# A change to a kernel

A Trainium2 kernel in raw Bass. Each change is traced through the code before it is run; then its result is given, and at the end why.

## The inputs

From the reference program:

~~~python
kernel_name = 'mk_adaln_ffn_d1_seqx_r2_6d2b80'
~~~

The reference program's inputs, by name, type and shape:

~~~text
x: float32 [4, 1024, 1024]
cond_2048: float32 [4, 1024]
L0_cond_W_ih: float32 [1024, 3072]
L0_cond_W_hh: float32 [1024, 3072]
L0_cond_b_ih: float32 [3072]
L0_cond_b_hh: float32 [3072]
L0_ffn_ln_gamma: float32 [1024]
L0_ffn_ln_beta: float32 [1024]
L0_ffn_spline_bases: float32 [64, 16, 16]
L0_ffn_spline_slopes: float32 [64, 16, 16]
L0_ffn_output_scale: float32 [64]
~~~

## The kernel

This version passes the check below. Parts that the changes do not touch are left out, as marked.

~~~python
import concourse.bass as bass
from concourse import mybir
from contextlib import ExitStack
F32 = mybir.dt.float32
F16 = mybir.dt.float16
BF16 = mybir.dt.bfloat16
I32 = mybir.dt.int32
ALU = mybir.AluOpType
ACT = mybir.ActivationFunctionType
AX = mybir.AxisListType
BATCH, SEQ, D = 4, 1024, 1024
P = 128
KB = D // P
# ... lines 14 to 16 left out
SETS = 2
COLS = CHUNKS // SETS * BATCH
# ... lines 19 to 21 left out
QW = 3 * QF
# ... lines 23 to 27 left out
TILES = LEN // 2
W_SCALE, S_SCALE = 1024.0, 256.0
UNSCALE = 1.0 / (W_SCALE * S_SCALE)
TOLERANCE = 2.0 ** -20
# ... lines 32 to 37 stand in the diff
PER_CLUSTER = 8
CLUSTERS = NT // PER_CLUSTER
LN_EPS = 1e-5
BIG = 1e30
# ... lines 42 to 46 left out
KX = 2
# ... lines 48 to 50 left out
BANKS = 8
def input_product(nc, ctx, t, W_ih, W_hh, b_ih, b_hh, xT, gi_dram, slopes, gamma, beta, gamma_t, beta_t,
                  out_scale, sign_dram, x_rows, hs_dram):
    def sb(name, shape, dt=F32):
        return ctx.enter_context(nc.sbuf_tensor(name, shape, dt))
    def sem(name):
        return ctx.enter_context(nc.semaphore(name))
# ... lines 58 to 68 left out
    acc = [ctx.enter_context(nc.psum_tensor(f"acc{i}", [P, CW], F32)) for i in range(BANKS)]
    sign_b = sb("sign_b", [P, D])
    w_loaded = [sem(f"w_loaded{i}") for i in range(2)]
    x_loaded = [sem(f"x_loaded{i}") for i in range(XPARTS)]
    x_hi_ready, x_lo_ready = sem("x_hi_ready"), sem("x_lo_ready")
    w_hi_ready, w_lo_ready = sem("w_hi_ready"), sem("w_lo_ready")
    acc_ready, acc_free = sem("acc_ready"), sem("acc_free")
    gi_stored = [sem(f"gi_stored{i}") for i in range(TB)]
    bias_loaded, bias_ready = sem("bias_loaded"), sem("bias_ready")
    slopes_loaded, slopes_summed, sign_ready = sem("slopes_loaded"), sem("slopes_summed"), sem("sign_ready")
# ... lines 79 to 84 left out
    with nc.Block() as block:
# ... lines 86 to 236 left out
        def _(pe):
            def products(u, e, ks):
                cb, tb = divmod(e, TB)
                for k in ks:
# ... lines 241 to 244 left out
                    last = nc.tensor.matmul(acc[e % BANKS][:], hi, wl, start=False, stop=k == KB - 1)
# ... lines 246 to 251 left out
            for kp in range(XPARTS):
                pe.wait_ge(w_lo_ready, kp + 1)
                pe.wait_ge(x_lo_ready, kp + 1)
                for e in range(TB):
                    last = products(0, e, range(kp * KX, (kp + 1) * KX))
# ... lines 257 to 271 left out
ROW_SCALE, ROW_ID, ROW_EXT, ROW = 2 * SLICE, 2 * SLICE + 1, 2 * SLICE + 2, 2 * SLICE + 4
# ... lines 273 to 278 left out
def recurrence(nc, ctx, t, h0, gi_dram, sums_dram, states_dram, hs_dram, x_rows, y_rows, tables):
    def sb(name, shape, dt=F32):
        return ctx.enter_context(nc.sbuf_tensor(name, shape, dt))
    def pb(name, shape, dt=F32):
        return ctx.enter_context(nc.psum_tensor(name, shape, dt))
    def sem(name):
        return ctx.enter_context(nc.semaphore(name))
# ... lines 286 to 324 left out
    keys = sb("keys", [P, NT])
    best = sb("best", [P, 1])
    hit = sb("hit", [P, NT])
    hit_ids = sb("hit_ids", [P, NT])
    tile_id = sb("tile_id", [P, 1])
    row_f = sb("row_f", [P, 1])
# ... lines 331 to 342 stand in the diff
    rz_sum_ready, hn_ready, rn_ready, n_sum_ready, z_old_ready, new_n_ready, h_ready, turned = (
        set_sems(n) for n in ("rz_sum_ready", "hn_ready", "rn_ready", "n_sum_ready", "z_old_ready", "new_n_ready", "h_ready", "turned"))
    rz_ready, not_z_ready, n_ready, hi_ready, lo_ready = (
# ... lines 346 to 348 left out
    curves_loaded, split_step = sem("curves_loaded"), sem("split_step")
    h0_loaded, start_shifted, start_step, gap_step, gap_ready, gap_summed, pass_judged, first_judged = (
        sem(n) for n in ("h0_loaded", "start_shifted", "start_step", "gap_step", "gap_ready", "gap_summed",
                         "pass_judged", "first_judged"))
    y_begun, y_added, h_tok_loaded, sum_ready, mean_ready, square_ready, var_ready, rstd_ready, shift_ready = (
        sem(n) for n in ("y_begun", "y_added", "h_tok_loaded", "sum_ready", "mean_ready", "square_ready", "var_ready",
                         "rstd_ready", "shift_ready"))
    xhat_ready, scaled_ready, signed_ready, signs_ready, hit_ready, tile_id_ready, hit_turned, hit_t_ready, affine_ready = (
        sem(n) for n in ("xhat_ready", "scaled_ready", "signed_ready", "signs_ready", "hit_ready", "tile_id_ready", "hit_turned",
# ... lines 358 to 364 stand in the diff
        return p * TILES + i + WARM // 2
    def steps_to(it, u):
        return it * 2 + (u + 1)
    def from_diffs(it):
        return it * 2 - pair_of(0, DIFF_TILE) * 2
    def one(i):
        return slice(i, i + 1) if isinstance(i, int) else bass.ds(i, 1)
    def flat(ap):
        return ap.rearrange("p j f -> p (j f)")
    def passes(eng, body):
        body(0, True)
        eng.wait_ge(pass_judged, 1)
        eng.sem_inc(wait_carrier, 1)
        with eng.If(eng.value_load(flag[0:1, 0:1], min_val=0, max_val=P) > 0):
            with eng.Fori(1, CHUNKS + 1) as p:
                with eng.If(eng.value_load(flag[0:1, 0:1], min_val=0, max_val=P) > 0):
                    body(p, False)
                    eng.wait_ge(pass_judged, p + 1)
                    eng.sem_inc(wait_carrier, 1)
    with nc.Block() as block:
        def pe_products(s, w, state, first, closing):
            for bank, a, b in ((rz_bank[s], 0, RZ), (n_bank[s], RZ, QW)):
                for j in range(JB):
                    for q in range(QUARTERS):
                        last = nc.tensor.matmul(bank[q * COLS:(q + 1) * COLS, 0:b - a], state[:, s, j], w[:, j, q * QW + a:q * QW + b],
                                                start=first and j == 0, stop=closing and j == JB - 1, skip_group_check=True)
                if closing:
                    last.then_inc((rz_done if a == 0 else n_done)[s], 1)
        def pe_step(pe, it, u, seeds, mode=FULL):
# ... lines 394 to 404 left out
        def pe_run(pe, it, u, seeds, mode=FULL, after=(None, None)):
            for s in pe_step(pe, it, u, seeds, mode):
                if after[s]:
                    after[s]()
        def pe_turn(pe, T):
# ... lines 410 to 420 stand in the diff
            pe.sem_inc(hit_turned, 1)
            with pe.Fori(0, WARM_HEADS // 2) as it:
                for u in range(2):
                    pe_run(pe, it, u, 1, HEADS)
            with pe.Fori(WARM_HEADS // 2, WARM // 2) as it:
                for u in range(2):
                    pe_run(pe, it, u, 1)
            def one_pass(p, first):
                seeds = p + 2
# ... lines 430 to 456 stand in the diff
            act.wait_ge(rz_sum_ready[s], n)
            nc.scalar.activation(rz[:, s], sums[:, s, 0:RZ], ACT.Sigmoid).then_inc(rz_ready[s], 1)
# ... lines 459 to 472 left out
        def act_diff(act, it, u, s):
            act.wait_ge(hi_ready[s], steps_to(it, u) + 2)
            nc.scalar.activation(rz[:, s, 0:QF], flat(hi[:, s]), ACT.Square,
                                 accum_out=diff_norm2[:, s, bass.ds(from_diffs(it) + (u + 1), 1)]).then_inc(diff_seen[s], 1)
# ... lines 477 to 491 left out
        def act_hit(act, T, tile):
            act.wait_ge(hit_turned, T + 1)
            nc.scalar.activation(hits_t[:, one(tile)].rearrange("t o p -> t (o p)"), hit_bank[0:NT, 0:P], ACT.Copy)\
              .then_inc(hit_t_ready, 1)
# ... lines 496 to 518 left out
                def tile(i, modes, routed):
                    it, T = pair_of(p, i), p * TILES + i
                    act_step(act, it, 0, 0, turns, modes[0], after_tanh=(lambda: act_signs(act, T - 1)) if routed else None)
                    if first and modes[0] == DIFFS:
                        act_diff(act, it, 0, 0)
                    act_step(act, it, 0, 1, turns, modes[0], after_tanh=lambda: act_sum(act, T))
                    if first and modes[0] == DIFFS:
                        act_diff(act, it, 0, 1)
                    act_step(act, it, 1, 0, turns, modes[1], after_tanh=lambda: act_squares(act, T))
                    if first and modes[1] != FULL:
                        act_diff(act, it, 1, 0)
                    act_step(act, it, 1, 1, turns, modes[1], after_gates=(lambda: act_hit(act, T - 1, i - 2)) if routed else None,
                             after_tanh=lambda: act_normalise(act, T, i - 1))
                    if first and modes[1] != FULL:
                        act_diff(act, it, 1, 1)
# ... lines 534 to 549 left out
        def dve_step(dve, it, u, s, seeds, mode=FULL):
# ... lines 551 to 584 left out
            if mode in (DIFFS, LAST):
                dve.wait_ge(turned[s], n + (seeds - 1))
# ... lines 587 to 589 left out
                nc.vector.scalar_tensor_tensor(out=flat(hi[:, s]), in0=flat(h_turned[:, s]), scalar=S_SCALE, in1=warm_state[:, s, u],
                                               op0=ALU.mult, op1=ALU.subtract).then_inc(hi_ready[s], 1)
            elif mode != HEADS:
                dve_low(dve, s, n + seeds)
        def dve_low(dve, s, n):
            dve.wait_ge(hi_ready[s], n)
            nc.vector.scalar_tensor_tensor(out=lo[:, s], in0=h_turned[:, s], scalar=S_SCALE, in1=hi[:, s],
                                           op0=ALU.mult, op1=ALU.subtract).then_inc(lo_ready[s], 1)
        def dve_signed(dve, T):
            dve.wait_ge(xhat_ready, T)
            nc.vector.tensor_tensor(signed[:], xhat[:], t["gamma_s"][:], ALU.mult).then_inc(scaled_ready, 1)
            dve.wait_ge(scaled_ready, T)
            nc.vector.tensor_tensor(signed[:], signed[:], t["beta_s"][:], ALU.add).then_inc(signed_ready, 1)
        def dve_route(dve, T):
            def step(ins, done):
                done[0] += 1
                ins.then_inc(route_step, 1)
                dve.wait_ge(route_step, T * ROUTE_STEPS + (done[0] - ROUTE_STEPS))
                return done[0]
# ... lines 609 to 611 left out
            done = [0]
            step(nc.vector.tensor_reduce(scores[:], signs[:].rearrange("p (t j) -> p t j", j=SLICE), AX.X, ALU.add), done)
            step(nc.vector.scalar_tensor_tensor(out=tkeys[:], in0=scores[:], scalar=float(TILE_UNIT), in1=t["tile_ramp"][:],
                                                op0=ALU.mult, op1=ALU.add), done)
            step(nc.vector.tensor_reduce(csums[:], by_cluster(tkeys), AX.X, ALU.add), done)
            step(nc.vector.scalar_tensor_tensor(
                out=by_cluster(keys), in0=csums[:].rearrange("p (c o) -> p c o", o=1).broadcast_to([P, CLUSTERS, PER_CLUSTER]),
                scalar=float(CLUSTER_UNIT), in1=by_cluster(tkeys), op0=ALU.mult, op1=ALU.add), done)
            assert step(nc.vector.tensor_reduce(best[:], keys[:], AX.X, ALU.max), done) == ROUTE_STEPS
            dve.wait_ge(hit_kept, T)
            dve.wait_ge(hit_turned, T)
# ... lines 623 to 628 stand in the diff
                for u in range(2):
                    dve.sem_inc(h_stored[s][u], 64)
            with dve.Fori(0, WARM_HEADS // 2) as it:
# ... lines 632 to 634 left out
            for s in range(SETS):
                dve_low(dve, s, WARM_HEADS + 1)
                dve.sem_inc(lo_ready[s], WARM_HEADS)
# ... lines 638 to 642 left out
            def begin(p, first):
                last = steps_to(pair_of(p, -1), 1)
                for s in range(SETS):
                    dve.wait_ge(lo_ready[s], last + (p + 1))
# ... lines 647 to 659 left out
                for s in range(SETS):
                    dve.wait_ge(turned[s], last + (p + 1))
                    dve_low(dve, s, last + (p + 2))
            def one_pass(p, first):
                seeds = p + 2
                begin(p, first)
# ... lines 666 to 685 stand in the diff
                        dve.sem_inc(lo_ready[s], WARM_FULL + 1)
                T = p * TILES + TILES
                last = steps_to(pair_of(p, TILES - 1), 1)
                for s in range(SETS):
# ... lines 690 to 695 stand in the diff
                dve.wait_ge(gap_step, p * 2 + 1)
                nc.vector.tensor_reduce(gap[:], gap_all[:], AX.XY, ALU.max, apply_absolute_value=True).then_inc(gap_step, 1)
                dve.wait_ge(gap_step, p * 2 + 2)
                if first:
# ... lines 700 to 702 left out
                    nc.vector.tensor_tensor(diff_both[:], diff_norm2[:, 0], diff_norm2[:, 1], ALU.add).then_inc(first_judged, 1)
                    dve.wait_ge(first_judged, 2)
                    nc.vector.tensor_reduce(diff_worst[:], diff_both[:], AX.X, ALU.max).then_inc(first_judged, 1)
# ... lines 706 to 708 left out
                else:
                    nc.vector.tensor_scalar(gap_over[:], gap[:], TOLERANCE, None, ALU.is_gt).then_inc(gap_ready, 1)
# ... lines 711 to 717 stand in the diff
            pool.sem_inc(wait_carrier, 1)
            nc.gpsimd.tensor_scalar(var_eps[:], square_sum[:], 1.0 / D, LN_EPS, ALU.mult, ALU.add).then_inc(var_ready, 1)
            pool.wait_ge(var_ready, T)
            nc.gpsimd.tensor_tensor(rstd[:, one(tile)], var_eps[:], t["neg_half"][:], ALU.pow).then_inc(rstd_ready, 1)
            pool.wait_ge(rstd_ready, T)
            nc.gpsimd.tensor_tensor(shift[:, one(tile)], neg_mean[:], rstd[:, one(tile)], ALU.mult).then_inc(shift_ready, 1)
        def pool_add(pool, T, tile):
            pool.wait_ge(h_tok_loaded, T * 16)
            pool.wait_ge(y_begun, T * 16)
            pool.sem_inc(wait_carrier, 1)
            pool.dma_start(y_rows[one(tile)].rearrange("o p f -> p (o f)"), h_tok[:], accum_op=ALU.add).then_inc(y_added, 16)
        def pool_keep(pool, T, tile):
            pool.wait_ge(tile_id_ready, T)
            nc.gpsimd.tensor_tensor(row_f[:], tile_id[:], t["token_row"][:, one(tile)], ALU.add).then_inc(row_known, 1)
            pool.wait_ge(row_known, T * 2 - 1)
            pool.sem_inc(wait_carrier, 1)
            nc.gpsimd.tensor_copy(row_now[:], row_f[:]).then_inc(row_known, 1)
            nc.gpsimd.tensor_copy(t["row_i"][:, one(tile)], row_f[:])
            nc.gpsimd.tensor_copy(hits[:, one(tile)].rearrange("p o t -> p (o t)"), hit[:]).then_inc(hit_kept, 1)
            pool.wait_ge(row_known, T * 2)
            pool.wait_ge(pick_kept, T)
            pool.sem_inc(wait_carrier, 1)
            pool.indirect_dma_start(out=pick_now[:], out_offset=None,
                                    in_=hs_dram.rearrange("i p (t j) -> (i p t) j", j=SLICE),
                                    in_offset=bass.IndirectOffsetOnAxis(ap=row_now[:, 0:1], axis=0)).then_inc(picked, 16)
        def pool_pick(pool, T, tile):
            pool.wait_ge(picked, T * 16)
            pool.sem_inc(wait_carrier, 1)
            nc.gpsimd.tensor_copy(t["picks"][:, one(tile)].rearrange("p o j -> p (o j)"), pick_now[:]).then_inc(pick_kept, 1)
        @block.gpsimd
        def _(pool):
            pool.sem_inc(hit_kept, 1)
            pool.sem_inc(pick_kept, 1)
            with pool.Fori(0, WARM_HEADS // 2) as it:
                for u in range(2):
                    for s in range(SETS):
                        pool.wait_ge(rz_ready[s], steps_to(it, u))
                        nc.gpsimd.tensor_tensor(z_old[:, s], rz[:, s, QF:RZ], h[:, s, 1 - u], ALU.mult).then_inc(z_old_ready[s], 1)
            done = [0]
            def step(ins):
                done[0] += 1
                ins.then_inc(split_step, 1)
                pool.wait_ge(split_step, done[0])
# ... lines 761 to 763 left out
            def row_step(ins):
# ... lines 765 to 770 left out
                def tile(i, kept):
                    T = p * TILES + i
                    pool_add(pool, T, i - 1)
                    if kept:
                        pool_keep(pool, T - 1, i - 2)
                    pool_scale(pool, T, i - 1)
                    if kept:
                        pool_pick(pool, T - 1, i - 2)
# ... lines 779 to 802 left out
        def load_sums(sp, pos, s, u):
            sp.dma_start(gi[:, s, u], sums_dram[bass.ds(pos - DIFF_FROM, 1), s].rearrange("o p f -> p (o f)")).then_inc(gi_loaded[s][u], 64)
# ... lines 805 to 809 left out
        def store_h(sp, it, tile, s, u):
            sp.wait_ge(h_ready[s], steps_to(it, u))
            sp.sem_inc(wait_carrier, 1)
            at = (u * SETS + s) * COLS
# ... lines 814 to 816 left out
        def load_h_tok(sp, T, tile):
            for s in range(SETS):
                for u in range(2):
                    sp.wait_ge(h_stored[s][u], T * 64 + 64)
                    sp.sem_inc(wait_carrier, 1)
            sp.wait_ge(y_added, T * 16 - 16)
            sp.sem_inc(wait_carrier, 1)
            sp.wait_ge(xhat_ready, T - 1)
            sp.sem_inc(wait_carrier, 1)
            sp.dma_start(h_tok[:], hs_dram[bass.ds(tile, 1)].rearrange("o p f -> p (o f)")).then_inc(h_tok_loaded, 16)
        def shift_starts(sp, it):
            sp.wait_ge(h_ready[1], steps_to(it, 1))
            sp.sem_inc(wait_carrier, 1)
# ... lines 830 to 836 left out
        def _(sp):
            for s in range(SETS):
                sp.sem_inc(sums_stored[s], 16)
                sp.sem_inc(state_stored[s], 16)
# ... lines 841 to 847 stand in the diff
                for u in range(2):
                    for s in range(SETS):
# ... lines 850 to 853 left out
            with sp.Fori(WARM_HEADS // 2, WARM // 2 - 1) as it:
# ... lines 855 to 860 left out
            def one_pass(p, first):
# ... lines 862 to 888 left out
                def next_diffs(i):
                    def load(s, u):
                        load_sums(sp, i * 2 + (2 + u), s, u)
                        sp.wait_ge(hi_ready[s], steps_to(pair_of(0, i), u) + 2)
                        sp.sem_inc(wait_carrier, 1)
                        load_state(sp, i * 2 + (2 + u), s, u)
                    return load
                def rows(i, load):
                    def after(s, u):
# ... lines 898 to 910 left out
                shift_starts(sp, pair_of(p, TILES - 1))
                sp.wait_ge(y_added, p * (TILES * 16) + TILES * 16)
                sp.sem_inc(wait_carrier, 1)
            passes(sp, one_pass)
def spline(nc, ctx, t, y_slices):
    def sb(name, shape, dt=F32):
# ... lines 917 to 931 stand in the diff
    span = sb("span", [P, TILES])
    span_eps = sb("span_eps", [P, TILES])
    rspan = sb("rspan", [P, TILES])
    off = sb("off", [P, TILES, SLICE])
    u_raw = sb("u_raw", [P, TILES, SLICE])
    u_clip = sb("u_clip", [P, TILES, SLICE])
    u_grid = sb("u_grid", [P, TILES, SLICE])
    near_i = sb("near_i", [P, TILES, SLICE], I32)
# ... lines 940 to 990 stand in the diff
            def step(ins):
# ... lines 992 to 1033 stand in the diff
                step(nc.vector.tensor_scalar(u_grid[:, s], u_clip[:, s], float(GRID), None, ALU.mult))
# ... lines 1035 to 1090 stand in the diff
    with nc.Block() as block:
        @block.gpsimd
        def _(pool):
            nc.gpsimd.memset(t["ident"][:], 0.0).then_inc(made, 1)
            pool.wait_ge(made, 1)
            nc.gpsimd.affine_select(out=t["ident"][:], in_=t["ident"][:], compare_op=ALU.not_equal, fill=1.0, base=0,
                                    pattern=[[-1, P]], channel_multiplier=1)
            nc.gpsimd.memset(t["ones"][:], 1.0)
            nc.gpsimd.memset(t["neg_half"][:], -0.5)
# ... lines 1100 to 1107 stand in the diff
            nc.gpsimd.iota(t["rows"][:, ROW_ID:ROW_ID + 1], pattern=[[0, 1]], base=0, channel_multiplier=1,
                           allow_small_or_imprecise_dtypes=True)
def program(nc, xT, x_rows, h0, W_ih, W_hh, b_ih, b_hh, gamma, beta, gamma_t, beta_t, slopes, tables, out_scale, y):
# ... lines 1111 to 1114 left out
    sign_dram = nc.dram_tensor("sign_scratch", [NT, SLICE], F32, kind="Internal").ap()
    with ExitStack() as ctx:
        shapes = {
            "w_hi": ([P, KB, 3 * D], F16), "w_lo": ([P, KB, 3 * D], F16),
            "h": ([P, SETS, 2, QF], F32), "hi": ([P, SETS, JB, COLS], F16),
# ... lines 1120 to 1126 stand in the diff
        t["const_made"] = ctx.enter_context(nc.semaphore("const_made"))
        constants(nc, t)
        with ExitStack() as phase:
            input_product(nc, phase, t, W_ih, W_hh, b_ih, b_hh, xT, gi_dram, slopes, gamma, beta, gamma_t, beta_t,
                          out_scale, sign_dram, x_rows, hs_dram)
        t["picks"] = ctx.enter_context(nc.sbuf_tensor("picks", [P, TILES, SLICE], F32))
        t["rstd"] = ctx.enter_context(nc.sbuf_tensor("rstd", [P, TILES], F32))
        t["shift"] = ctx.enter_context(nc.sbuf_tensor("shift", [P, TILES], F32))
# ... lines 1135 to 1141 stand in the diff
            recurrence(nc, phase, t, h0, gi_dram, sums_dram, states_dram, hs_dram, x_rows,
                       y.rearrange("(i p) f -> i p f", p=P), tables)
        with ExitStack() as phase:
            spline(nc, phase, t, y.rearrange("r (t j) -> (r t) j", j=SLICE))
def kernel(x, cond_2048, L0_cond_W_ih, L0_cond_W_hh, L0_cond_b_ih, L0_cond_b_hh, L0_ffn_ln_gamma, L0_ffn_ln_beta,
           L0_ffn_spline_bases, L0_ffn_spline_slopes, L0_ffn_output_scale):
# ... lines 1148 to 1150 left out
    def lay(a):
        return np.ascontiguousarray(a)
# ... lines 1153 to 1158 left out
    arrays = {
        "xT": lay(steps.transpose(5, 3, 4, 2, 1, 0).reshape(D, TOKENS)),
        "x_rows": lay(steps.transpose(3, 4, 2, 1, 0, 5).reshape(TILES, P, D)),
        "h0": lay(np.asarray(cond_2048).reshape(BATCH, QUARTERS, QF).transpose(1, 0, 2)),
        "W_ih": lay(by_quarter(L0_cond_W_ih)), "W_hh": lay(w_hh),
        "b_ih": lay(by_quarter(L0_cond_b_ih)), "b_hh": lay(by_quarter(L0_cond_b_hh)),
        "gamma": lay(np.asarray(L0_ffn_ln_gamma).reshape(1, D)), "beta": lay(np.asarray(L0_ffn_ln_beta).reshape(1, D)),
# ... lines 1166 to 1173 stand in the diff
    args = [nc.dram_tensor(f"in_{n}", a.shape, mybir.dt.from_np(a.dtype), kind="ExternalInput").ap() for n, a in arrays.items()]
    y = nc.dram_tensor("y", (TOKENS, D), F32, kind="ExternalOutput").ap()
    program(nc, *args, y)
    got = run_bass_kernel_spmd(nc, [{f"in_{n}": a for n, a in arrays.items()}], core_ids=[0]).results[0]["y"]
    got = np.asarray(got).reshape(TILES, 2, SETS, CHUNKS // SETS, BATCH, D)
    return lay(got.transpose(4, 3, 2, 0, 1, 5).reshape(BATCH, SEQ, D))
~~~

## The check

Each version is built for the chip and then run in the instruction-level simulator with its race detector on. The run must end, and the outputs must be finite and agree with the reference within bounds. A version can fail by a data race, a semaphore race, a deadlock, NaN or inf, wrong values, a read of memory that it has not written, or a refusal by the build. The simulator fills memory that was never written with NaN and refuses most reads of bytes that still belong to an earlier tile. The race detector takes semaphore waits and drains, with what follows from them, as order. Queue order serves between TensorE's matmuls and transposes, except in the row-tile case below; on another engine it does not order a compute instruction's write after an earlier compute instruction's read, whatever the distance. It also counts as data races, when nothing orders them, two engines on one PSUM bank and 32-partition quadrant, reads included; two matmuls from different row tiles of one tiling mode into one bank and quadrant; and two Pool instructions in which different Q7 cores both read or both write the same 16 partitions, the cores being counted from each operand's start partition. A wait on an engine's compute instruction covers its earlier compute instructions. Most reads of SBUF or PSUM bytes last written under another tensor's name are refused, padding included.

## Change 1, to the kernel above

~~~diff
--- before.py
+++ after.py
@@ -32,6 +32,10 @@
 DIFF_BOUND = 2.0 ** -8
 DIFF_FROM = LEN - WARM_FULL
 DIFF_TILE = DIFF_FROM // 2
+EARLY = DIFF_TILE - 4
+ENDS_TILES = ((0, EARLY), (EARLY, TILES - 2), (TILES - 2, TILES))
+ENDS_STEPS = 15
+ENDS_MOST = max(b - a for a, b in ENDS_TILES)
 NT = 64
 SLICE = D // NT
 GRID = 16
@@ -331,12 +335,18 @@
     pick_now = sb("pick_now", [P, SLICE])
     row_now = sb("row_now", [P, 1], I32)
     affine_left = sb("affine_left", [NT, 2, 2 * SLICE])
+    normal = sb("normal", [P, ENDS_MOST, SLICE])
+    tok_ends = sb("tok_ends", [P, 2, ENDS_MOST])
+    miss = sb("miss", [P, ENDS_MOST, NT])
+    ends_hit = sb("ends_hit", [P, ENDS_MOST, NT])
+    batch_ends = sb("batch_ends", [P, 2, NT])
     curves, *curves_left = (a[0:NT, 0:2 * SLICE * GRID] for a in (xhat, signed, h_tok))
     rstd, shift, hits, hits_t = t["rstd"], t["shift"], t["hits"], t["hits_t"]
     rz_bank = [pb(f"rz_bank{s}", [P, 512]) for s in range(SETS)]
     n_bank = [pb(f"n_bank{s}", [P, 512]) for s in range(SETS)]
     hit_bank = pb("hit_bank", [P, 512])
     misc_bank = pb("misc_bank", [P, 512])
+    affine = pb("affine", [P, TILES, 2 * SLICE])
     gi_loaded, gi_n_loaded, warm_state_loaded, h_stored = (
         slot_sems(n) for n in ("gi_loaded", "gi_n_loaded", "warm_state_loaded", "h_stored"))
     rz_done, n_done = set_sems("rz_done"), set_sems("n_done")
@@ -358,7 +368,7 @@
                          "hit_t_ready", "affine_ready"))
     wait_carrier = sem("wait_carrier2")
     row_known, hit_kept, picked, pick_kept = (sem(n) for n in ("row_known", "hit_kept", "picked", "pick_kept"))
-    route_step, rows_split = sem("route_step"), sem("rows_split")
+    route_step, rows_split, ends_step = sem("route_step"), sem("rows_split"), sem("ends_step")
     ROUTE_STEPS = 5
     FULL, HEADS, KEPT, DIFFS, LAST = range(5)
     def pair_of(p, i):
@@ -410,11 +420,13 @@
             pe.wait_ge(hit_ready, T)
             pe.sem_inc(wait_carrier, 1)
             nc.tensor.transpose(hit_bank[0:NT, 0:P], hit[:], t["ident"][:]).then_inc(hit_turned, 1)
-        def pe_affine(pe, tiles):
-            for i in tiles:
+        def pe_affine(pe, p, batch):
+            a, b = ENDS_TILES[batch]
+            pe.wait_ge(hit_t_ready, p * TILES + b)
+            pe.sem_inc(wait_carrier, 1)
+            for i in range(a, b):
                 for part in range(3):
-                    last = nc.tensor.matmul(t["affine"][:, i], hits_t[:, i], t["affine_parts"][:, part],
-                                            start=part == 0, stop=part == 2)
+                    last = nc.tensor.matmul(affine[:, i], hits_t[:, i], t["affine_parts"][:, part], start=part == 0, stop=part == 2)
             last.then_inc(affine_ready, 1)
         @block.tensor
         def _(pe):
@@ -430,27 +442,28 @@
                 with pe.Fori(0, 2) as i:
                     for u in range(2):
                         pe_run(pe, pair_of(p, i), u, seeds)
-                with pe.Fori(2, DIFF_TILE if first else TILES) as i:
-                    pe_run(pe, pair_of(p, i), 0, seeds)
+                def tile(i, ends=None):
+                    pe_run(pe, pair_of(p, i), 0, seeds, after=(ends, None))
                     pe_run(pe, pair_of(p, i), 1, seeds, after=(None, lambda: pe_turn(pe, p * TILES + i - 1)))
+                with pe.Fori(2, DIFF_TILE - 2 if first else TILES) as i:
+                    tile(i)
                 if first:
+                    pe.wait_ge(rows_split, 5)
+                    tile(DIFF_TILE - 2, lambda: pe_affine(pe, 0, 0))
+                    tile(DIFF_TILE - 1)
                     with pe.Fori(DIFF_TILE, TILES) as i:
                         pe_run(pe, pair_of(0, i), 0, seeds, DIFFS)
                         pe_run(pe, pair_of(0, i), 1, seeds, DIFFS, after=(None, lambda: pe_turn(pe, i - 1)))
+                else:
+                    pe_affine(pe, p, 0)
                 T = p * TILES + TILES
+                pe_affine(pe, p, 1)
                 pe_turn(pe, T - 1)
                 pe.wait_ge(gap_ready, p + 1)
                 nc.tensor.matmul(misc_bank[:, 64:65], t["ones"][:], gap_over[:], start=True, stop=True)\
                   .then_inc(gap_summed, 1)
-                if first:
-                    pe.wait_ge(rows_split, 5)
-                pe.wait_ge(hit_t_ready, T - 1)
-                pe.sem_inc(wait_carrier, 1)
-                pe_affine(pe, range(TILES - 1))
                 pe_turn(pe, T)
-                pe.wait_ge(hit_t_ready, T)
-                pe.sem_inc(wait_carrier, 1)
-                pe_affine(pe, (TILES - 1,))
+                pe_affine(pe, p, 2)
             passes(pe, one_pass)
         def act_step(act, it, u, s, turns, mode=FULL, after_gates=None, after_tanh=None):
             n = steps_to(it, u)
@@ -623,6 +636,43 @@
             nc.vector.tensor_scalar(hit[:], keys[:], best[:], None, ALU.is_equal).then_inc(hit_ready, 1)
             nc.vector.scalar_tensor_tensor(out=hit_ids[:], in0=keys[:], scalar=best[:], in1=t["tile_ids"][:],
                                            op0=ALU.is_equal, op1=ALU.mult, accum_out=tile_id[:]).then_inc(tile_id_ready, 1)
+        def dve_ends(dve, p, batch, part):
+            a, b = ENDS_TILES[batch]
+            n = b - a
+            done = p * (len(ENDS_TILES) * ENDS_STEPS) + batch * ENDS_STEPS
+            def step(k, ins):
+                ins.then_inc(ends_step, 1)
+                dve.wait_ge(ends_step, done + k)
+            def of_slice(ap):
+                return ap.rearrange("p (i o) -> p i o", o=1).broadcast_to([P, n, SLICE])
+            def of_experts(ap):
+                return ap.rearrange("p (i o) -> p i o", o=1).broadcast_to([P, n, NT])
+            scaled, records = normal[:, 0:n], t["records"][:, a:b]
+            low, high = tok_ends[:, 0, 0:n], tok_ends[:, 1, 0:n]
+            hit_ends, by_expert = ends_hit[:, 0:n], ends_hit[:, 0:n].rearrange("p i t -> p t i")
+            if part == 0:
+                dve.wait_ge(pick_kept, p * TILES + (b + 1))
+                dve.sem_inc(wait_carrier, 1)
+                step(1, nc.vector.tensor_tensor(scaled, t["picks"][:, a:b], of_slice(rstd[:, a:b]), ALU.mult))
+                step(2, nc.vector.tensor_tensor(scaled, scaled, of_slice(shift[:, a:b]), ALU.add))
+                dve.wait_ge(affine_ready, p * len(ENDS_TILES) + (batch + 1))
+                dve.sem_inc(wait_carrier, 1)
+                step(3, nc.vector.tensor_tensor(scaled, scaled, affine[:, a:b, 0:SLICE], ALU.mult))
+                step(4, nc.vector.tensor_tensor(records, scaled, affine[:, a:b, SLICE:2 * SLICE], ALU.add))
+                step(5, nc.vector.tensor_reduce(low, records, AX.X, ALU.min))
+                step(6, nc.vector.tensor_reduce(high, records, AX.X, ALU.max))
+            elif part == 1:
+                step(7, nc.vector.tensor_scalar(miss[:, 0:n], hits[:, a:b], 0.0, BIG, ALU.is_equal, ALU.mult))
+                step(8, nc.vector.tensor_tensor(hit_ends, hits[:, a:b], of_experts(low), ALU.mult))
+                step(9, nc.vector.tensor_tensor(hit_ends, hit_ends, miss[:, 0:n], ALU.add))
+            elif part == 2:
+                step(10, nc.vector.tensor_reduce(batch_ends[:, 0], by_expert, AX.X, ALU.min))
+                step(11, nc.vector.tensor_tensor(t["ends"][:, 0], batch_ends[:, 0], t["ends"][:, 0] if batch else batch_ends[:, 0], ALU.min))
+                step(12, nc.vector.tensor_tensor(hit_ends, hits[:, a:b], of_experts(high), ALU.mult))
+            else:
+                step(13, nc.vector.tensor_tensor(hit_ends, hit_ends, miss[:, 0:n], ALU.subtract))
+                step(14, nc.vector.tensor_reduce(batch_ends[:, 1], by_expert, AX.X, ALU.max))
+                step(15, nc.vector.tensor_tensor(t["ends"][:, 1], batch_ends[:, 1], t["ends"][:, 1] if batch else batch_ends[:, 1], ALU.max))
         @block.vector
         def _(dve):
             for s in range(SETS):
@@ -666,20 +716,25 @@
                 for u in range(2):
                     for s in range(SETS):
                         dve_step(dve, pair_of(p, 0), u, s, seeds)
-                def tile(i, modes, routed):
+                def tile(i, modes, routed, ends=None):
                     it, T = pair_of(p, i), p * TILES + i
                     dve_step(dve, it, 0, 0, seeds, modes[0])
+                    if ends is not None:
+                        dve_ends(dve, 0, 0, ends)
                     dve_step(dve, it, 0, 1, seeds, modes[0])
                     if routed:
                         dve_route(dve, T - 1)
                     dve_step(dve, it, 1, 0, seeds, modes[1])
+                    if ends is not None:
+                        dve_ends(dve, 0, 0, ends + 1)
                     dve_step(dve, it, 1, 1, seeds, modes[1])
                     dve_signed(dve, T)
                 tile(1, (FULL, FULL), False)
-                with dve.Fori(2, DIFF_TILE - 1 if first else TILES) as i:
+                with dve.Fori(2, DIFF_TILE - 2 if first else TILES) as i:
                     tile(i, (FULL, FULL), True)
                 if first:
-                    tile(DIFF_TILE - 1, (FULL, LAST), True)
+                    tile(DIFF_TILE - 2, (FULL, FULL), True, 0)
+                    tile(DIFF_TILE - 1, (FULL, LAST), True, 2)
                     with dve.Fori(DIFF_TILE, TILES) as i:
                         tile(i, (DIFFS, DIFFS), True)
                     for s in range(SETS):
@@ -690,6 +745,10 @@
                     dve.wait_ge(h_ready[s], last)
                 nc.vector.tensor_copy(next_start[:, 1], h[:, 0, 1]).then_inc(start_step, 1)
                 dve_route(dve, T - 1)
+                if not first:
+                    for part in range(4):
+                        dve_ends(dve, p, 0, part)
+                dve_ends(dve, p, 1, 0)
                 dve.wait_ge(start_step, p + 2)
                 dve.wait_ge(start_shifted, p * 64 + 128)
                 nc.vector.tensor_tensor(gap_all[:], next_start[:], h_start[:], ALU.subtract).then_inc(gap_step, 1)
@@ -711,7 +770,12 @@
                 dve.wait_ge(gap_summed, p + 1)
                 nc.vector.tensor_copy(flag[:], misc_bank[0:1, 64:65]).then_inc(pass_judged, 1)
                 dve_signed(dve, T)
+                dve_ends(dve, p, 1, 1)
                 dve_route(dve, T)
+                dve_ends(dve, p, 1, 2)
+                dve_ends(dve, p, 1, 3)
+                for part in range(4):
+                    dve_ends(dve, p, 2, part)
             passes(dve, one_pass)
         def pool_scale(pool, T, tile):
             pool.wait_ge(square_ready, T)
@@ -841,7 +905,7 @@
             for u in range(2):
                 for s in range(SETS):
                     load_gi(sp, LEN - WARM + u, s, u)
-            sp.dma_start(curves, tables.rearrange("t a f -> t (a f)")).then_inc(curves_loaded, 16)
+            sp.dma_start(curves, tables[:]).then_inc(curves_loaded, 16)
             for q in range(QUARTERS):
                 sp.dma_start(next_start[q * COLS:q * COLS + BATCH, 0], h0[q]).then_inc(h0_loaded, 16)
             with sp.Fori(0, WARM_HEADS // 2) as it:
@@ -917,15 +981,8 @@
         return ctx.enter_context(nc.sbuf_tensor(name, shape, dt))
     def sem(name):
         return ctx.enter_context(nc.semaphore(name))
-    rows, hits, hits_t, curve_parts, row_i = t["rows"], t["hits"], t["hits_t"], t["curve_parts"], t["row_i"]
-    records = sb("records", [P, TILES, SLICE])
-    centred = sb("centred", [P, TILES, SLICE])
-    scaled = sb("scaled", [P, TILES, SLICE])
-    tok_ends = sb("tok_ends", [P, 2, TILES])
-    miss = sb("miss", [P, TILES, NT])
-    ends_hit = sb("ends_hit", [P, 2, TILES, NT])
-    ends = sb("ends", [P, 2, NT])
-    ends_ready = sem("ends_ready")
+    rows, hits_t, curve_parts, row_i, records = t["rows"], t["hits_t"], t["curve_parts"], t["row_i"], t["records"]
+    HALVES = tuple(1 << k for k in reversed(range(GRID.bit_length() - 1)))
     row_parts = sb("row_parts", [NT, 3, 4], BF16)
     row_left = sb("row_left", [NT, 2, 4])
     per_tok = sb("per_tok", [P, TILES, 4])
@@ -940,51 +997,54 @@
     near = sb("near", [P, TILES, SLICE])
     above = sb("above", [P, TILES, SLICE])
     cell = sb("cell", [P, TILES, SLICE])
+    cell_i = sb("cell_i", [P, TILES, SLICE], I32)
+    in_upper = sb("in_upper", [P, len(HALVES), TILES, SLICE], I32)
     local = sb("local", [P, TILES, SLICE])
-    RING = 8
-    cell_off = sb("cell_off", [P, RING, SLICE, GRID])
-    chosen = sb("chosen", [P, 3, 2, SLICE, GRID])
-    curve = sb("curve", [P, TILES, 2, SLICE])
     rise = sb("rise", [P, TILES, SLICE])
     value = sb("value", [P, TILES, SLICE])
     delta = sb("delta", [P, TILES, SLICE])
-    tok_bank = [ctx.enter_context(nc.psum_tensor(f"tok_bank{i}", [P, 512], F32)) for i in range(2)]
-    turn_bank = tok_bank[1]
-    curve_bank = ctx.enter_context(nc.psum_tensor("curve_bank", [P, 4, 512], F32))
-    TILE_SETS = ((0, 4), (4, 12), (12, 20), (20, 28), (28, 32))
-    ADD_LAG = 8
-    ext_turned, row_step, rows_split, tok_ready, tok_used, curve_ready, curve_used, cell_ready = (
-        sem(n) for n in ("ext_turned", "row_step", "rows_split", "tok_ready", "tok_used", "curve_ready", "curve_used", "cell_ready"))
-    math_step, cells_known, summed, delta_ready, added = (
-        sem(n) for n in ("math_step", "cells_known", "summed", "delta_ready", "added"))
+    GROUPS, at = [], 0
+    while at < TILES:
+        GROUPS.append((at, min(at + (3 if len(GROUPS) % 2 else 4), TILES)))
+        at = GROUPS[-1][1]
+    CELLS = ((0, 4), (4, 18), (18, TILES))
+    tok_bank = ctx.enter_context(nc.psum_tensor("tok_bank", [P, 512], F32))
+    turn_bank = tok_bank[0:NT, 4 * TILES:4 * TILES + 2 * P]
+    curve_bank = ctx.enter_context(nc.psum_tensor("curve_bank", [P, 7, 512], F32))
+    ends_turned, row_step, rows_split, tok_ready, tok_known, curve_ready, curve_used = (
+        sem(n) for n in ("ends_turned", "row_step", "rows_split2", "tok_ready", "tok_known", "curve_ready", "curve_used"))
+    math_step, delta_ready, added = (sem(n) for n in ("math_step", "delta_ready", "added"))
+    def curves_of(g):
+        a, b = GROUPS[g]
+        first = 4 * (g % 2)
+        return curve_bank[:, first:first + b - a].rearrange("p i (j c g) -> p (i j) c g", c=2, g=GRID)
     with nc.Block() as block:
         @block.tensor
         def _(pe):
-            pe.wait_ge(ends_ready, 1)
             for e in range(2):
-                ins = nc.tensor.transpose(turn_bank[0:NT, e * P:(e + 1) * P], ends[:, e], t["ident"][:])
-            ins.then_inc(ext_turned, 1)
-            pe.wait_ge(rows_split, 1)
-            def per_token(n):
-                a, b = TILE_SETS[n]
-                if n >= 2:
-                    pe.wait_ge(tok_used, n - 1)
+                ins = nc.tensor.transpose(turn_bank[:, e * P:(e + 1) * P], t["ends"][:, e], t["ident"][:])
+            ins.then_inc(ends_turned, 1)
+            def curves(g):
+                if g >= 2:
+                    pe.wait_ge(curve_used, g - 1)
+                a, b = GROUPS[g]
                 for i in range(a, b):
                     for part in range(3):
-                        ins = nc.tensor.matmul(tok_bank[n % 2][:, (i - a) * 4:(i - a + 1) * 4], hits_t[:, i], row_parts[:, part],
+                        ins = nc.tensor.matmul(curve_bank[:, 4 * (g % 2) + i - a], hits_t[:, i], curve_parts[:, part],
+                                               start=part == 0, stop=part == 2)
+                ins.then_inc(curve_ready, 1)
+            def per_token(a, b):
+                for i in range(a, b):
+                    for part in range(3):
+                        ins = nc.tensor.matmul(tok_bank[:, i * 4:(i + 1) * 4], hits_t[:, i], row_parts[:, part],
                                                start=part == 0, stop=part == 2)
                 ins.then_inc(tok_ready, 1)
-            per_token(0)
-            for n, (a, b) in enumerate(TILE_SETS):
-                if n + 1 < len(TILE_SETS):
-                    per_token(n + 1)
-                for i in range(a, b):
-                    if i >= 4:
-                        pe.wait_ge(curve_used, i - 3)
-                    for part in range(3):
-                        ins = nc.tensor.matmul(curve_bank[:, i % 4], hits_t[:, i], curve_parts[:, part],
-                                               start=part == 0, stop=part == 2)
-                    ins.then_inc(curve_ready, 1)
+            curves(0)
+            pe.wait_ge(rows_split, 1)
+            for a, b in CELLS:
+                per_token(a, b)
+            for g in range(1, len(GROUPS)):
+                curves(g)
         @block.vector
         def _(dve):
             done = [0]
@@ -992,42 +1052,22 @@
                 done[0] += 1
                 ins.then_inc(math_step, 1)
                 dve.wait_ge(math_step, done[0])
-            def of_token(ap):
-                return ap.rearrange("p (i o) -> p i o", o=1).broadcast_to([P, TILES, SLICE])
-            def of_tile(ap):
-                return ap.rearrange("p (i o) -> p i o", o=1).broadcast_to([P, TILES, NT])
-            gamma, beta = t["affine"][:, :, 0:SLICE], t["affine"][:, :, SLICE:2 * SLICE]
-            nc.vector.tensor_scalar(miss[:], hits[:], 0.0, BIG, ALU.is_equal, ALU.mult)
-            step(nc.vector.tensor_tensor(centred[:], t["picks"][:], of_token(t["rstd"][:]), ALU.mult))
-            step(nc.vector.tensor_tensor(centred[:], centred[:], of_token(t["shift"][:]), ALU.add))
-            step(nc.vector.tensor_tensor(scaled[:], centred[:], gamma, ALU.mult))
-            step(nc.vector.tensor_tensor(records[:], scaled[:], beta, ALU.add))
-            step(nc.vector.tensor_reduce(tok_ends[:, 0], records[:], AX.X, ALU.min))
-            step(nc.vector.tensor_tensor(ends_hit[:, 0], hits[:], of_tile(tok_ends[:, 0]), ALU.mult))
-            step(nc.vector.tensor_tensor(ends_hit[:, 0], ends_hit[:, 0], miss[:], ALU.add))
-            step(nc.vector.tensor_reduce(ends[:, 0], ends_hit[:, 0].rearrange("p i t -> p t i"), AX.X, ALU.min))
-            step(nc.vector.tensor_reduce(tok_ends[:, 1], records[:], AX.X, ALU.max))
-            step(nc.vector.tensor_tensor(ends_hit[:, 1], hits[:], of_tile(tok_ends[:, 1]), ALU.mult))
-            step(nc.vector.tensor_tensor(ends_hit[:, 1], ends_hit[:, 1], miss[:], ALU.subtract))
-            nc.vector.tensor_reduce(ends[:, 1], ends_hit[:, 1].rearrange("p i t -> p t i"), AX.X, ALU.max).then_inc(ends_ready, 1)
-            dve.wait_ge(ext_turned, 1)
-            step(nc.vector.tensor_reduce(rows[:, ROW_EXT:ROW_EXT + 1], turn_bank[0:NT, 0:P], AX.X, ALU.min))
-            step(nc.vector.tensor_reduce(rows[:, ROW_EXT + 1:ROW], turn_bank[0:NT, P:2 * P], AX.X, ALU.max))
+            dve.wait_ge(ends_turned, 1)
+            step(nc.vector.tensor_reduce(rows[:, ROW_EXT:ROW_EXT + 1], turn_bank[:, 0:P], AX.X, ALU.min))
+            step(nc.vector.tensor_reduce(rows[:, ROW_EXT + 1:ROW], turn_bank[:, P:2 * P], AX.X, ALU.max))
             split_exactly(nc.vector, dve, [row_parts[:, i] for i in range(3)], [row_left[:, i] for i in range(2)],
                           rows[:, ROW_SCALE:ROW], step).then_inc(rows_split, 1)
             def wide(ap):
                 return ap.rearrange("p (i o) -> p i o", o=1).broadcast_to([P, ap.shape[1], SLICE])
             def cells(n):
-                a, b = TILE_SETS[n]
+                a, b = CELLS[n]
                 s = slice(a, b)
                 scale, tile_id, low, high = (per_tok[:, s, f] for f in range(4))
                 dve.wait_ge(tok_ready, n + 1)
-                nc.vector.tensor_copy(per_tok[:, s], tok_bank[n % 2][:, 0:4 * (b - a)].rearrange("p (i f) -> p i f", f=4))\
-                  .then_inc(tok_used, 1)
-                dve.wait_ge(tok_used, n + 1)
+                step(nc.vector.tensor_copy(per_tok[:, s], tok_bank[:, 4 * a:4 * b].rearrange("p (i f) -> p i f", f=4)))
                 step(nc.vector.tensor_tensor(span[:, s], high, low, ALU.subtract))
                 step(nc.vector.tensor_scalar(span_eps[:, s], span[:, s], 1e-8, None, ALU.add))
-                step(nc.vector.tensor_tensor(off[:, s], records[:, s, 0:SLICE], wide(low), ALU.subtract))
+                step(nc.vector.tensor_tensor(off[:, s], records[:, s], wide(low), ALU.subtract))
                 step(nc.vector.reciprocal(rspan[:, s], span_eps[:, s]))
                 step(nc.vector.tensor_tensor(u_raw[:, s], off[:, s], wide(rspan[:, s]), ALU.mult))
                 step(nc.vector.tensor_scalar(u_clip[:, s], u_raw[:, s], 0.0, 1.0 - 1e-6, ALU.max, ALU.min))
@@ -1035,56 +1075,37 @@
                 step(nc.vector.tensor_copy(near_i[:, s], u_grid[:, s]))
                 step(nc.vector.tensor_copy(near[:, s], near_i[:, s]))
                 step(nc.vector.tensor_tensor(above[:, s], near[:, s], u_grid[:, s], ALU.is_gt))
-                nc.vector.tensor_tensor(cell[:, s], near[:, s], above[:, s], ALU.subtract).then_inc(cells_known, 1)
-                dve.wait_ge(cells_known, n + 1)
+                step(nc.vector.tensor_tensor(cell[:, s], near[:, s], above[:, s], ALU.subtract))
+                step(nc.vector.tensor_copy(cell_i[:, s], cell[:, s]))
+                for k, half in enumerate(HALVES):
+                    nc.vector.tensor_scalar(in_upper[:, k, s], cell_i[:, s], half, None, ALU.bitwise_and)
                 step(nc.vector.tensor_tensor(local[:, s], u_grid[:, s], cell[:, s], ALU.subtract))
-            def choose(i):
-                dve.wait_ge(cell_ready, i + 1)
-                dve.wait_ge(curve_ready, i + 1)
-                away = cell_off[:, i % RING].rearrange("p j g -> p (j g)").rearrange("p (o f) -> p o f", o=1)
-                nc.vector.scalar_tensor_tensor(
-                    out=chosen[:, i % 3].rearrange("p a j g -> p a (j g)"), in0=away.broadcast_to([P, 2, SLICE * GRID]),
-                    scalar=0.0, in1=curve_bank[:, i % 4].rearrange("p (a f) -> p a f", a=2), op0=ALU.is_equal, op1=ALU.mult)\
-                  .then_inc(curve_used, 1)
-            cells(0)
-            choose(0)
-            for n, (a, b) in enumerate(TILE_SETS):
-                if n + 1 < len(TILE_SETS):
-                    cells(n + 1)
-                for i in range(a, b):
-                    if i >= 2:
-                        dve.wait_ge(summed, i - 1)
-                    if i + 1 < TILES:
-                        choose(i + 1)
-                    dve.wait_ge(curve_used, i + 1)
-                    nc.vector.tensor_reduce(curve[:, i], chosen[:, i % 3], AX.X, ALU.add).then_inc(summed, 1)
-                dve.wait_ge(summed, b)
+            def choose(g):
+                a, b = GROUPS[g]
                 s = slice(a, b)
-                step(nc.vector.tensor_tensor(rise[:, s], curve[:, s, 1], local[:, s], ALU.mult))
-                step(nc.vector.tensor_tensor(value[:, s], curve[:, s, 0], rise[:, s], ALU.add))
+                curve = curves_of(g)
+                dve.wait_ge(curve_ready, g + 1)
+                for k, half in enumerate(HALVES):
+                    upper = in_upper[:, k, s].rearrange("p i j -> p (i j)").rearrange("p (m c g) -> p m c g", c=1, g=1)
+                    step(nc.vector.copy_predicated(curve[:, :, :, 0:half], upper.broadcast_to([P, (b - a) * SLICE, 2, half]),
+                                                   curve[:, :, :, half:2 * half]))
+                base, slope = (curve[:, :, c, 0].rearrange("p (i j) -> p i j", j=SLICE) for c in range(2))
+                step(nc.vector.tensor_tensor(rise[:, s], slope, local[:, s], ALU.mult))
+                nc.vector.tensor_tensor(value[:, s], base, rise[:, s], ALU.add).then_inc(curve_used, 1)
+                dve.wait_ge(curve_used, g + 1)
                 nc.vector.tensor_tensor(delta[:, s], value[:, s], wide(per_tok[:, s, 0]), ALU.mult).then_inc(delta_ready, 1)
+            for n, (a, b) in enumerate(CELLS):
+                cells(n)
+                for g, (first, last) in enumerate(GROUPS):
+                    if a <= first < b:
+                        choose(g)
         @block.gpsimd
         def _(pool):
-            def add(i):
-                for n, (a, b) in enumerate(TILE_SETS):
-                    if i == a:
-                        pool.wait_ge(delta_ready, n + 1)
-                pool.indirect_dma_start(out=y_slices[:], out_offset=bass.IndirectOffsetOnAxis(ap=row_i[:, i:i + 1], axis=0),
-                                        in_=delta[:, i], in_offset=None, compute_op=ALU.add).then_inc(added, 16)
-            for i in range(TILES):
-                for n, (a, b) in enumerate(TILE_SETS):
-                    if i == a:
-                        pool.wait_ge(cells_known, n + 1)
-                if i >= RING:
-                    pool.wait_ge(curve_used, i - RING + 1)
-                nc.gpsimd.tensor_tensor(
-                    cell_off[:, i % RING], cell[:, i].rearrange("p (j o) -> p j o", o=1).broadcast_to([P, SLICE, GRID]),
-                    t["grid_ramp"][:].rearrange("p (o g) -> p o g", o=1).broadcast_to([P, SLICE, GRID]), ALU.subtract)\
-                  .then_inc(cell_ready, 1)
-                if i >= ADD_LAG:
-                    add(i - ADD_LAG)
-            for i in range(TILES - ADD_LAG, TILES):
-                add(i)
+            for g, (a, b) in enumerate(GROUPS):
+                pool.wait_ge(delta_ready, g + 1)
+                for i in range(a, b):
+                    pool.indirect_dma_start(out=y_slices[:], out_offset=bass.IndirectOffsetOnAxis(ap=row_i[:, i:i + 1], axis=0),
+                                            in_=delta[:, i], in_offset=None, compute_op=ALU.add).then_inc(added, 16)
             pool.wait_ge(added, 16 * TILES)
 def constants(nc, t):
     made = t["const_made"]
@@ -1100,8 +1121,6 @@
             nc.gpsimd.iota(t["tile_ramp"][:], pattern=[[-1, CLUSTERS], [-PER_CLUSTER, PER_CLUSTER]], base=TILE_UNIT - 1, channel_multiplier=0,
                            allow_small_or_imprecise_dtypes=True)
             nc.gpsimd.iota(t["tile_ids"][:], pattern=[[1, NT]], base=0, channel_multiplier=0,
-                           allow_small_or_imprecise_dtypes=True)
-            nc.gpsimd.iota(t["grid_ramp"][:], pattern=[[1, GRID]], base=0, channel_multiplier=0,
                            allow_small_or_imprecise_dtypes=True)
             nc.gpsimd.iota(t["token_row"][:], pattern=[[P * NT, TILES]], base=0, channel_multiplier=NT,
                            allow_small_or_imprecise_dtypes=True)
@@ -1120,7 +1139,7 @@
             "flag": ([1, 1], I32), "bias_hn": ([P, QF], F32),
             "gamma_s": ([P, D], F32), "beta_s": ([P, D], F32),
             "ident": ([P, P], F32), "ones": ([P, P], F32), "neg_half": ([P, 1], F32),
-            "tile_ramp": ([P, NT], F32), "tile_ids": ([P, NT], F32), "grid_ramp": ([P, GRID], F32),
+            "tile_ramp": ([P, NT], F32), "tile_ids": ([P, NT], F32),
             "token_row": ([P, TILES], F32), "rows": ([NT, ROW], F32),
         }
         t = {n: ctx.enter_context(nc.sbuf_tensor(n, s, d)) for n, (s, d) in shapes.items()}
@@ -1135,7 +1154,8 @@
         t["row_i"] = ctx.enter_context(nc.sbuf_tensor("row_i", [P, TILES], I32))
         t["affine_parts"] = ctx.enter_context(nc.sbuf_tensor("affine_parts", [NT, 3, 2 * SLICE], BF16))
         t["hits"] = ctx.enter_context(nc.sbuf_tensor("hits", [P, TILES, NT], BF16))
-        t["affine"] = ctx.enter_context(nc.psum_tensor("affine", [P, TILES, 2 * SLICE], F32))
+        t["records"] = ctx.enter_context(nc.sbuf_tensor("records", [P, TILES, SLICE], F32))
+        t["ends"] = ctx.enter_context(nc.sbuf_tensor("ends", [P, 2, NT], F32))
         t["hits_t"] = ctx.enter_context(nc.sbuf_tensor("hits_t", [NT, TILES, P], BF16))
         t["curve_parts"] = ctx.enter_context(nc.sbuf_tensor("curve_parts", [NT, 3, 2 * SLICE * GRID], BF16))
         with ExitStack() as phase:
@@ -1166,8 +1186,8 @@
         "gamma_t": lay(np.asarray(L0_ffn_ln_gamma).reshape(NT, SLICE)),
         "beta_t": lay(np.asarray(L0_ffn_ln_beta).reshape(NT, SLICE)),
         "slopes": lay(np.asarray(L0_ffn_spline_slopes).reshape(NT, SLICE * GRID)),
-        "tables": lay(np.stack([np.asarray(L0_ffn_spline_bases).reshape(NT, -1),
-                                np.asarray(L0_ffn_spline_slopes).reshape(NT, -1)], axis=1)),
+        "tables": lay(np.stack([np.asarray(L0_ffn_spline_bases).reshape(NT, SLICE, GRID),
+                                np.asarray(L0_ffn_spline_slopes).reshape(NT, SLICE, GRID)], axis=2).reshape(NT, -1)),
         "out_scale": lay(np.asarray(L0_ffn_output_scale).reshape(NT, 1)),
     }
     nc = bacc.Bacc("TRN2", target_bir_lowering=False, num_devices=1)
~~~

### Trace

1. The diff in order.
 - Constants: `EARLY`, `ENDS_TILES`, `ENDS_STEPS`, `ENDS_MOST` are new.
 - Recurrence: SBUF `normal`, `tok_ends`, `miss`, `ends_hit`, `batch_ends` are added. PSUM `affine` [P,32,32] moves in, and semaphore `ends_step` is new.
 - PE: `pe_affine` becomes three batches with their own `hit_t_ready` waits. Its first batch moves into tile DIFF_TILE-2, and the `rows_split` wait moves earlier.
 - DVE: `dve_ends` has 15 steps per batch and is interleaved with the recurrence.
 - SP: the `curves` load now takes `tables[:]`, which is already 2-D.
 - Spline: the two token banks become one `tok_bank`, which also holds `turn_bank`. `curve_bank` grows to 7 banks. `cell_off`, `chosen` and `curve` go. `cell_i`, `in_upper` and `copy_predicated` arrive. `TILE_SETS` and `tok_used` give way to `CELLS` and `GROUPS`.
 - Pool: the comparison work is removed and only the adds remain.
 - Constants and tensors: `grid_ramp` is gone. `records` and `ends` become shared. The host tables are interleaved as (slice, base/slope, grid).

2. PSUM space. SLICE = 1024/64 = 16 and TILES = 32. The recurrence has rz_bank 2, n_bank 2, hit 1, misc 1, and `affine` at 32*32*4 = 4096 bytes, 2 banks, so 8. The spline has 1 + 7 = 8, and `affine` was released with its phase. Both phases fit exactly. Nothing in the spline reads `t["affine"]` any more.

3. `pe_affine(pe, 0, 0)`: can its wait be met? It waits `hit_t_ready >= EARLY`, which is DIFF_TILE-4. `act_hit(act, T - 1, i - 2)` at tile i raises the count to i-1, so tile DIFF_TILE-3 gives DIFF_TILE-4. PE reaches the batch in tile DIFF_TILE-2, and the value came one tile earlier. The producer of `rows_split >= 5` lies in left-out pool lines, so its timing cannot be set down from print.

4. `dve_ends(0,0,part 0)` waits `pick_kept >= EARLY + 1`. Pool primes the semaphore with 1, and `pool_pick(pool, T - 1, i - 2)` at tile DIFF_TILE-3 makes it DIFF_TILE-3 = EARLY+1. That is met without help from the waiting tile. `affine_ready >= 1` comes from the PE batch in the same tile after set 0, which needs no later DVE work. Batch 1 waits for 31, and tile 31's pick gives 31. Batch 2 waits for 33 and needs the two last picks, whose code is left out.

5. Counts on `ends_step`: the base is p*45 + batch*15. Pass 0 runs parts 0,1 in tile DIFF_TILE-2 and parts 2,3 in the next. Batch 1 then runs 0,1,2,3 around the route, and batch 2 follows. The steps are 1..45 in order, each waited before the next. `ends` is taken from `batch_ends` when batch is 0, so no unwritten read occurs.

6. Banks of `affine`: tiles 0-15 are in one, 16-31 in the other. In pass 0, does DVE's read of batch 0 meet PE's write of batch 1? Batch 1 waits `hit_t_ready >= 30`, which needs a DVE route issued long after step 4 of batch 0, so it is ordered. Batch 2 waits for 32, which needs `dve_route(dve, T)`, after batch 1's reads.

7. In a later pass the same question differs. PE issues `pe_affine(pe, p, 0)` and then `pe_affine(pe, p, 1)` with only ACT's count p*32+30 between. DVE reads `affine[:, 0:EARLY]` after `affine_ready >= p*3+1`. The route before it waits `hit_turned >= p*32+31`, and that transpose (`pe_turn` in tile 31) stands before both PE batches. If EARLY exceeds 16, or the split falls inside a bank, read and write share a bank unordered. This depends on a second pass running and on WARM_FULL, which is not printed.

8. Spline groups: (0,4),(4,7),(7,11),(11,14),(14,18),(18,21),(21,25),(25,28),(28,32), nine in all. They align with `CELLS` at 4 and 18. Even groups use banks 0-3 and odd groups banks 4-6. `curves(2)` waits `curve_used >= 1`, raised by group 0's `value`, whose wait-chained predecessors include every `copy_predicated`. `curves(8)` waits 7, so group 6 is finished. PE and DVE are then always in different curve banks.

9. `copy_predicated`: the mask is SBUF I32 [P, 64, 2, half] for four tiles. The data input is one PSUM tensor, and the output is fp32 PSUM. The PSUM page's limit of one PSUM tensor input is respected for the data. Halves 8,4,2,1 select by cell bits and leave the choice in column 0. For each half, the source `half:2*half` and destination `0:half` are disjoint. `rise` and `value` read one PSUM tensor and one SBUF tensor. The last `in_upper` write is covered by the step on `local`. No fault is visible.

10. `tok_bank`, first use: PE transposes into columns 128..383, and `ends_turned` gates the DVE reductions. PE then waits `rows_split >= 1` before `per_token(0,4)`. The reductions were step-waited before the split, so this part is ordered.

11. `tok_bank`, second use. PE runs `for a, b in CELLS: per_token(a, b)` with no wait inside. `per_token(0,4)` writes columns 0..15 and its last matmul raises `tok_ready` to 1. PE goes straight on to `per_token(4,18)`, 42 matmuls writing columns 16..71, then `per_token(18,32)`, another 42 writing 72..127.
 DVE in `cells(0)` does `dve.wait_ge(tok_ready, n + 1)` with value 1 and then `tensor_copy(per_tok[:, s], tok_bank[:, 4 * a:4 * b]...)`, reading columns 0..15 on all 128 partitions.

12. Does anything order that read against the second and third sets? The removed code had two token banks and `pe.wait_ge(tok_used, n - 1)`. Both are gone. The next PE wait is `curve_used` in `curves(2)`, after all of the token matmuls. DVE's wait at value 1 covers only the first set. The columns are disjoint, but bank and all four quadrants are the same. The Trainium skill's PSUM page counts a TensorE write beside a VectorE read of one bank and quadrant as a collision even at disjoint columns, and says the bank should be guarded by semaphore. `cells(1)` has the same exposure against set 2.

13. Pool: `delta_ready >= g+1` is reached once per group, nine times, matching the loop. `per_tok` and `records` are written under the names read. These places are sound.

14. Weighing. Step 11's pair has no ordering edge and happens on every run that reaches the spline; the copy is released exactly as PE starts on 42 more writes to that bank. Step 7's pair is conditional on a second pass. The waits traced in the recurrence can be met, apart from producers left out. The forecast is a data race, a PSUM bank conflict on `tok_bank` between the matmuls of `per_token(4, 18)` and the copy in `cells(0)`.

Verdict before the run: it fails with a data race (chance of passing: 6 in 100).

### Result

The version failed with a data race.

~~~text
PsumBankConflict: PSUM bank conflict (core 0): DVE READ(tok_bank) and the earlier PE WRITE(tok_bank) both use PSUM bank 0, partitions 0-31, and nothing orders them: the earlier instruction is PE instruction #34996 and engine DVE is only synchronized with PE instructions through #34971.
Prior Instruction I-14762 :  PE Matmult out=[dt.float32@tok_bank_set+48:[[512, 128], [1, 4]]] in=[dt.bfloat16@row_parts_set:[[12, 64], [1, 4]], dt.bfloat16@hits_t_set+1536:[[4096, 64], [1, 128]]] start_tensor_calc=True stop_tensor_calc=False tile_size=(64, 128) tile_position=(0, 0) 
Current Instruction I-14930 : DVE TensorCopy wait:S[tok_ready]>=1 out=[dt.float32@per_tok_set:[[128, 128], [1, 16]]] in=[dt.float32@tok_bank_set:[[512, 128], [1, 16]]]  update:S[math_step]++1
~~~

## Trying a fix

Steps 11 and 12 found it. PE Matmult #34996 writes `tok_bank+48`, tile 12 in `per_token(4, 18)`; DVE TensorCopy waits only `tok_ready>=1`, through #34971, tile 3's last matmul. DVE must await all three sets. Step 7's `affine` pair gets the same cure.

~~~diff
--- before.py
+++ after.py
@@ -747,4 +747,6 @@
                 dve_route(dve, T - 1)
                 if not first:
+                    dve.wait_ge(affine_ready, p * len(ENDS_TILES) + 2)
+                    dve.sem_inc(wait_carrier, 1)
                     for part in range(4):
                         dve_ends(dve, p, 0, part)
@@ -1064,5 +1066,5 @@
                 s = slice(a, b)
                 scale, tile_id, low, high = (per_tok[:, s, f] for f in range(4))
-                dve.wait_ge(tok_ready, n + 1)
+                dve.wait_ge(tok_ready, len(CELLS))
                 step(nc.vector.tensor_copy(per_tok[:, s], tok_bank[:, 4 * a:4 * b].rearrange("p (i f) -> p i f", f=4)))
                 step(nc.vector.tensor_tensor(span[:, s], high, low, ALU.subtract))
~~~

`tok_ready` reaches 3 after the last token matmul, and PE waits for no DVE copy on the way, so every read of `tok_bank` follows every write without a deadlock. In a later pass, batch 1 needs only hits routed before the new wait, so `affine_ready` can reach `p * 3 + 2`. No space is added. The spline code after the first copy has not yet run; a fault in `copy_predicated` or the adds could still show. Chance of passing: 80 in 100.

The patched version passed the check.

The run confirms that the patched order passes the check; it was not run on a chip. The patch cures the fault: no token matmul remains when DVE first copies `per_tok`. It gives up the overlap of `cells(0)` with the later sets. "DVE must await all three sets" is too strong: PE could wait for the copy. "every read of `tok_bank` follows every write" is false: both reductions read `turn_bank` before `per_token(0, 4)`. No run tested the `affine_ready` hunk alone, so it is not proven.

## Why change 1 failed

The deciding rule, given by the check's text and the message, is that two engines on one PSUM bank and quadrant need an order, even at disjoint columns. Before the change, two alternating token banks and `pe.wait_ge(tok_used, n - 1)` kept the engines apart. The Trainium skill's PSUM page measured such a pair returning mostly wrong read data, so on a chip the copy could read wrong data when the accesses overlap in time.

The trace in hindsight. Steps 11 and 12 decided it, with the right cause and the right pair. Steps 3 and 4 left the `rows_split` producer and the last two picks to unprinted lines. The patched version keeps both waits and ends, so neither blocks there.

Step 7's doubt was not settled by a run: in a later pass `pe_affine(pe, p, 1)` may write a bank of `affine` that DVE still reads for batch 0, unless EARLY is 16. The patched version orders that pair with a wait for `affine_ready`. Its pass does not show whether a second pass ran or what EARLY is, so it does not show that the wait was needed.

To carry over. When alternating PSUM banks are merged into one and the producer's wait on the reader is dropped, check every matmul into that bank against every read of it by the other engine, by bank and quadrant, not by column. A ready count raised after one set orders that set and what PE issued before it, not the sets that follow.
